# A change to a kernel

A Trainium2 kernel in raw Bass. Each change is traced through the code before it is run; then its result is given, and at the end why.

## The inputs

From the reference program:

~~~python
kernel_name = 'mk_lm_tower_d1_tok_ids768_r4_78b94b'
~~~

The reference program's inputs, by name, type and shape:

~~~text
x: int32 [16, 128]
mask_BS_i1_0: int32 [16, 128]
L0_tok_word_emb: float32 [50257, 192]
L0_tok_pos_emb: float32 [512, 192]
L0_tok_type_emb: float32 [2, 192]
L0_tok_ln_gamma: float32 [192]
L0_tok_ln_beta: float32 [192]
L0_attn_w_qkv: float32 [576, 192]
L0_attn_w_proj: float32 [192, 192]
L0_attn_b_proj: float32 [192]
L0_ffn_Wsc: float32 [192, 4]
L0_ffn_bsc: float32 [4]
L0_ffn_W1c: float32 [4, 192, 768]
L0_ffn_b1c: float32 [4, 768]
L0_ffn_W2c: float32 [4, 768, 192]
L0_ffn_b2c: float32 [4, 192]
L0_ffn_Wsu: float32 [192, 4]
L0_ffn_bsu: float32 [4]
L0_ffn_W1u: float32 [4, 192, 768]
L0_ffn_b1u: float32 [4, 768]
L0_ffn_W2u: float32 [4, 768, 192]
L0_ffn_b2u: float32 [4, 192]
~~~

## The kernel

This version passes the check below. Parts that the changes do not touch are left out, as marked.

~~~python
from contextlib import ExitStack
import concourse.bass as bass
from concourse import mybir
F32 = mybir.dt.float32
F16 = mybir.dt.float16
BF16 = mybir.dt.bfloat16
I32 = mybir.dt.int32
ALU = mybir.AluOpType
ACT = mybir.ActivationFunctionType
AX = mybir.AxisListType.X
ds = bass.ds
P = 128
SEQS = 16
NT = SEQS
N = NT * P
D = 192
D2 = D - P
DX = 2 * P
# ... lines 19 to 21 left out
CH = HEADS // RG
QC = CH * P
F = 768
FC = F // P
E = 4
CAP = N // E
LAG = 6
# ... lines 29 to 32 left out
XS = 2.0 ** 11
VS = 2.0 ** -3
UN = 1.0 / (XS * XS)
# ... lines 36 to 44 left out
def upto(engine, semaphore, count):
    if not isinstance(count, int) or count > 0:
        engine.wait_ge(semaphore, count)
def clip(count, most):
    return min(count, most) if isinstance(count, int) else count
def within(i, n):
    return not isinstance(i, int) or 0 <= i < n
def build(nc, ids, types, word, pos, type_emb, gamma, beta, wqkvp, b_proj,
          wr, wexp, b1, b2, xrows, out):
    with ExitStack() as ctx:
        def sb(name, shape, dt):
            return ctx.enter_context(nc.sbuf_tensor(name, shape, dt))
        def sem(name):
            return ctx.enter_context(nc.semaphore(name))
        ident = sb("ident", [P, P], F32)
        before = sb("before", [P, P], F16)
# ... lines 61 to 78 left out
        bproj_sb = sb("bproj_sb", [P, D], F32)
        wr_sb = sb("wr_sb", [P, 2, 2 * E], F32)
        b1_sb = sb("b1_sb", [P, 2 * E, FC], F32)
        b2_sb = sb("b2_sb", [P, 2 * E, D], F32)
        AC = 2 * QC + D + D
        w_hi = sb("w_hi", [P, AC], F16)
        w_lo = sb("w_lo", [P, AC], F16)
        w_mix = sb("w_mix", [P, AC], F16)
        w_tmp = sb("w_tmp", [P, AC], F16)
# ... lines 88 to 94 left out
        row_xs = sb("row_xs", [P, P], F16)
        bias_h = sb("bias_h", [P, 2, D], F16)
        bias_rows = sb("bias_rows", [P, D], F16)
        stats = sb("stats", [P, 3, 6], F32)
        mv = sb("mv", [P, 2, 3, 2], F32)
        vare = sb("vare", [P, 3], F32)
        rstd = sb("rstd", [P, 2, 3], F32)
        xn = sb("xn", [P, 2, DX], F32)
# ... lines 103 to 106 left out
        q_sb = sb("q_sb", [P, 2, QC], F32)
        k_sb = sb("k_sb", [P, 2, QC], F32)
        v_sb = sb("v_sb", [P, 2, HEADS, 2 * HD], F32)
        o_t = sb("o_t", [P, QC], F32)
# ... lines 111 to 121 left out
        x2t = sb("x2t", [P, 2, P], F32)
# ... lines 123 to 146 left out
        late = sb("late", [P, 3, NT, E], F32)
        dropped = sb("dropped", [P, NT], F32)
        ohx = sb("ohx", [P, NT + 1, E], F16)
        ends = sb("ends", [P, 3, 2 * E], F32)
        ge = sb("ge", [P, TC, E - 1], F32)
        tile_e = sb("tile_e", [P, TC], F32)
        pos2 = sb("pos2", [P, NT, E], F32)
        pos3 = sb("pos3", [P, NT, E], F32)
# ... lines 155 to 160 stand in the diff
        scale_c = scale[:, :].rearrange("p (i r) -> p i r", r=2)[:, :, 0]
        st = stage
        bias_f = st[:, 2 * AC:2 * AC + 2 * D].rearrange("p (a d) -> p a d", a=2)
        bias_m = st[:, 2 * AC + 2 * D:2 * AC + 4 * D].rearrange("p (a d) -> p a d", a=2)
        oh_s = st[:, 0:N // 2].bitcast(F16).rearrange("p (t s) -> p t s", t=NT)
        at0 = N // 2 + 3 * F
        oh_t = st[:, at0:at0 + NT * TC].rearrange("p (i t) -> p i t", i=NT)
        oh_m = st[:, at0 + NT * TC:at0 + 2 * NT * TC].bitcast(F16).rearrange("p (i a t) -> p i a t", i=NT, a=2)
# ... lines 169 to 175 left out
        act = st[:, N // 2:N // 2 + 2 * F].rearrange("p (a f) -> p a f", a=2)
        bank = ctx.enter_context(nc.psum_tensor("bank", [P, 8, 512], F32))
        V_BANK, X2_BANK, T_BANK, Q_BANK = 4, 5, 6, 7
        s_ids, s_emb, s_small, s_wqkv, s_biases, s_b2 = sem("s_ids"), sem("s_emb"), sem("s_small"), sem("s_wqkv"), sem("s_biases"), sem("s_b2")
        s_exp = [sem("s_exp0"), sem("s_exp1")]
        s_exp2 = sem("s_exp2")
        s_word = [sem(f"s_word{n}") for n in range(4)]
# ... lines 183 to 185 left out
        s_const, s_pconst, s_types, s_pt = sem("s_const"), sem("s_pconst"), sem("s_types"), sem("s_pt")
        s_bproj, s_add, s_e, s_zero = sem("s_bproj"), sem("s_add"), sem("s_e"), sem("s_zero")
        s_dconst = sem("s_dconst")
        s_whi, s_wsplit, s_ehi, s_esplit = sem("s_whi"), sem("s_wsplit"), sem("s_ehi"), sem("s_esplit")
        s_warm = sem("s_warm")
        s_st = [sem(f"s_st{n}") for n in range(3)]
        s_mv = [sem(f"s_mv{n}") for n in range(3)]
# ... lines 193 to 199 stand in the diff
        s_max = [sem(f"s_max{r}") for r in range(RG)]
        s_P = [sem(f"s_P{r}") for r in range(RG)]
        s_PT = [sem(f"s_PT{r}") for r in range(RG)]
        s_PTe = [sem(f"s_PTe{r}") for r in range(RG)]
        s_OT, s_OB = sem("s_OT"), sem("s_OB")
        s_O, s_rd, s_att = sem("s_O"), sem("s_rd"), sem("s_att")
        s_xn2 = sem("s_xn2")
        s_X2, s_x2t, s_lg = sem("s_X2"), sem("s_x2t"), sem("s_lg")
# ... lines 208 to 215 left out
        s_w1 = sem("s_w1")
        s_XT, s_xhi, s_xlo = sem("s_XT"), sem("s_xhi"), sem("s_xlo")
        s_H = [sem("s_H0"), sem("s_H1")]
        s_g = [sem("s_g0"), sem("s_g1")]
        s_Y, s_yb, s_y = sem("s_Y"), sem("s_yb"), sem("s_y")
        N_CONST = 11
        wide = lambda t: t.rearrange("p t d -> p (t d)")
# ... lines 223 to 229 stand in the diff
                experts[0:1, ds(first, n)], engines=[engine], min_val=0, max_val=2 * E - 1,
                skip_runtime_bounds_check_because="a count of E - 1 comparisons, plus 0 or E")[1]
            for m in range(n):
                found[first + m] = got[m]
        block = ctx.enter_context(nc.Block())
        @block.sync
        def _(sp):
            sp.dma_start(ids_sb[:, :], ids).then_inc(s_ids, 16)
# ... lines 238 to 248 stand in the diff
                upto(sp, s_esplit, 2 * (x - 1))
# ... lines 250 to 255 stand in the diff
                if at_step.get(i - 1, 0) in (1, 3):
                    load_first(at_step[i - 1] // 2 + 2)
                if within(i - 1, 4 * E) and i % 2 == 1:
                    load_second((i - 1) // 2)
                n = i - 3
                if within(n, NT):
                    sp.wait_ge(s_h2, n + 1)
                    upto(sp, s_out0, 16 * n)
                    sp.dma_start(out[ds(n * P, P), :], h2[:, n % 2, :]).then_inc(s_out0, 16)
                n = i - 4
                if within(n, NT):
                    sp.wait_ge(s_xn2, n + 1)
                    upto(sp, s_x, 32 * n)
                    sp.dma_start(xrows[ds(n * P, P), 0:D], xn2[:, n % 2, 0:D]).then_inc(s_x, 16)
                    sp.dma_start(xrows[ds(n * P, P), D:DX], xn2[:, n % 2, P:D]).then_inc(s_x, 16)
            each_step(body)
            sp.dma_start(wide(b2_sb[:, :, :]), b2.broadcast_to([P, 2 * E * D])).then_inc(s_b2, 16)
# ... lines 273 to 275 left out
        def _(pool):
# ... lines 277 to 286 left out
            pool.memset(low_rows[P // 2:P, :], XS).then_inc(s_const, 1)
            pool.wait_ge(s_const, 4)
            pool.iota(low_heads_i[:, :], pattern=[[0, 1]], base=0, channel_multiplier=1).then_inc(s_const, 1)
            def word_rows(n):
                pool.indirect_dma_start(
                    out=h[:, n, :], out_offset=None, in_=word,
                    in_offset=bass.IndirectOffsetOnAxis(ap=ids_sb[:, n:n + 1], axis=0)).then_inc(s_word[n % 4], 16)
            def embedding(n):
                pool.wait_ge(s_word[n % 4], 16 * (n // 4 + 1))
                pool.tensor_tensor(h[:, n, :], h[:, n, :], pos_sb[:, :], ALU.add).then_inc(s_add, 1)
            def roots(n):
                upto(pool, s_mv[0], clip(n + 1, NT))
                upto(pool, s_mv[1], clip(n, NT))
                upto(pool, s_mv[2], n - LAG + 1)
                pool.tensor_scalar(vare[:, :], mv[:, n % 2, :, 1], EPS, None, ALU.add).then_inc(s_ve, 1)
                upto(pool, s_h, clip(n - 1, NT))
                pool.wait_ge(s_ve, n + 1)
                pool.tensor_tensor(rstd[:, n % 2, :], vare[:, :], minus_half[:, :], ALU.pow).then_inc(s_rs, 1)
            def first_norm(n):
                pool.wait_ge(s_rs, n + 2)
                upto(pool, s_T, n - 1)
                at = (n + 1) % 2
                for lo, to in ((0, 0), (P, D)):
                    pool.tensor_scalar(xn[:, n % 2, to:to + D - lo], h[:, n, lo:], mv[:, at, 1, 0:1], rstd[:, at, 1:2],
                                       ALU.subtract, ALU.mult).then_inc(s_xn, 1)
            def second_norm(n):
                pool.wait_ge(s_rs, n + LAG + 1)
                upto(pool, s_X2, n - 1)
                upto(pool, s_x, 32 * (n - 1))
                at = (n + LAG) % 2
                pool.tensor_scalar(xn2[:, n % 2, 0:D], h2[:, n % 2, :], mv[:, at, 2, 0:1], rstd[:, at, 2:3],
                                   ALU.subtract, ALU.mult).then_inc(s_xn2, 1)
            pool.wait_ge(s_ids, 16)
# ... lines 320 to 333 stand in the diff
                    first_norm(i + 3)
                if 3 <= i + 7 < NT:
                    word_rows(i + 7)
                if within(i - 2, NT):
                    second_norm(i - 2)
                if within(i + 6, NT):
                    embedding(i + 6)
            each_step(body)
            pool.wait_ge(s_pperm_in, 1)
            pool.tensor_tensor(oh_m[:, :, 1, 0:TC], oh_t[:, :, 0:TC],
                               scale_c.unsqueeze(2).broadcast_to([P, NT, TC]), ALU.mult).then_inc(s_pperm, 1)
# ... lines 345 to 353 left out
            def scatter(o):
# ... lines 355 to 360 left out
                pool.indirect_dma_start(
                    out=out, out_offset=bass.IndirectOffsetOnAxis(ap=idx_out[:, o:o + 1], axis=0),
                    in_=y[:, o % YB, :], in_offset=None, bounds_check=N - 1, oob_is_err=False,
                    compute_op=ALU.add).then_inc(s_scatter[o % YB], 16)
# ... lines 365 to 374 left out
        def _(act_e):
            act_e.wait_ge(s_wqkv, 32)
            act_e.wait_ge(s_const, 5)
            act_e.activation(w_hi[:, :], st[:, 0:AC], ACT.Copy, scale=XS).then_inc(s_whi, 1)
            act_e.activation(w_tmp[:, :], st[:, AC:2 * AC], ACT.Copy, scale=low_rows[:, :]).then_inc(s_whi, 1)
# ... lines 380 to 382 left out
            def piece_hi(n):
                x = n // 2
                act_e.wait_ge(s_exp[x % 2], 16 * (x // 2 + 1))
                if n % 2 == 0:
                    act_e.activation(e_w[:, x, 0:F], w1_f[:, x % 2, 0:F], ACT.Copy, scale=XS).then_inc(s_ehi, 1)
# ... lines 388 to 391 left out
            def queries(n):
                if within(n, NT):
                    act_e.wait_ge(s_Q, n + 1)
                    act_e.activation(q_sb[:, n % 2, :], bank[:, Q_BANK, 0:QC], ACT.Copy,
# ... lines 396 to 404 left out
            def turned(n, r):
                if within(n, NT):
                    act_e.wait_ge(s_PT[r], n + 1)
                    upto(act_e, s_O, n)
                    act_e.activation(probs_t[:, r, :, :].rearrange("p c k -> p (c k)"),
                                     bank[:, r, 0:QC], ACT.Copy).then_inc(s_PTe[r], 1)
            def rows_hi(n):
                if within(n, NT + 3):
                    act_e.wait_ge(s_T, n + 1)
                    upto(act_e, s_VY, n)
                    lo, hi = (0 if within(n, NT) else DX), (2 * DX if within(n - 3, NT) else DX)
                    act_e.activation(t_hi[:, lo:hi], bank[:, T_BANK, lo:hi], ACT.Copy, scale=XS).then_inc(s_Thi, 1)
# ... lines 417 to 423 stand in the diff
                if within(n, NT):
                    act_e.wait_ge(s_O, n + 1)
                    upto(act_e, s_OB, n)
                    act_e.activation(o_t[:, :], bank[:, Q_BANK, 0:QC], ACT.Copy).then_inc(s_OT, 1)
            def halves_hi(i):
                if i in at_step:
                    piece_hi(at_step[i])
# ... lines 431 to 449 left out
            def expert_hi(t):
                act_e.wait_ge(s_XT, t + 1)
                upto(act_e, s_H[1], t - 1)
                act_e.activation(xg_hi[:, t % 2, :], bank[:, 4, 0:DX], ACT.Copy,
                                 scale=XS).then_inc(s_xhi, 1)
# ... lines 455 to 458 left out
            for t in range(TT):
# ... lines 460 to 468 left out
                for half in range(2):
                    act_e.wait_ge(s_H[half], t + 1)
                    for f in range(half * 3, half * 3 + 3):
                        ins = act_e.activation(
# ... lines 473 to 475 left out
                            scale=UN)
                    ins.then_inc(s_g[half], 1)
        @block.vector
        def _(dve):
            stt = dve.scalar_tensor_tensor
# ... lines 481 to 485 left out
            dve.tensor_scalar(low_heads[:, :], low_heads_i[:, :], UN * SCORE / HD, None, ALU.mult).then_inc(s_dconst, 1)
            dve.memset(mv[:, :, :, :].rearrange("p a m c -> p (a m c)"), 1.0).then_inc(s_zero, 1)
            for n in range(2):
                dve.memset(xn2[:, n, D:DX], 1.0).then_inc(s_zero, 1)
            dve.wait_ge(s_emb, 16 * 3)
            dve.tensor_tensor(pos_sb[:, :], pos_sb[:, :], ty[:, 0, :], ALU.add).then_inc(s_pt, 1)
            dve.tensor_tensor(ty[:, 1, :], ty[:, 1, :], ty[:, 0, :], ALU.subtract).then_inc(s_pt, 1)
            dve.tensor_copy(types_f[:, :], types_sb[:, :]).then_inc(s_types, 1)
# ... lines 494 to 510 stand in the diff
                dve.tensor_tensor(bias_f[:, 1, :], bias_f[:, 1, :], bias_h[:, 1, :], ALU.subtract).then_inc(s_bias, 1)
# ... lines 512 to 524 stand in the diff
                    dve.wait_ge(ready, n + 1)
                    dve.bn_stats(out=stats[:, m, :], in_=source).then_inc(s_st[m], 1)
            def bn_aggr(m, n, at, used, count):
                if within(n, NT):
                    upto(dve, used, count)
                    dve.wait_ge(s_st[m], n + 1)
                    dve.bn_aggr(out=mv[:, at, m, :], in_=stats[:, m, :]).then_inc(s_mv[m], 1)
            def piece_lo(n):
# ... lines 533 to 535 left out
                stt(out=e_w[:, x, F + n % 2 * F:2 * F + n % 2 * F], in0=w1_f[:, x % 2, n % 2 * F:(n % 2 + 1) * F],
                    scalar=XS, in1=high, op0=ALU.mult, op1=ALU.subtract).then_inc(s_esplit, 1)
            def maxima(n, r):
                if within(n, NT):
                    dve.wait_ge(s_S[r // 2], n + 1)
                    upto(dve, s_P[r], n)
                    dve.tensor_reduce(negmax[:, r, :], bank[:, r, 0:QC].rearrange("p (c k) -> p c k", c=CH),
                                      AX, ALU.max, negate=True).then_inc(s_max[r], 1)
            def type_rows(n):
                if within(n, NT):
                    dve.wait_ge(s_add, n + 1)
                    stt(out=h[:, n, :], in0=ty[:, 1, :], scalar=types_f[:, n:n + 1], in1=h[:, n, :], op0=ALU.mult,
                        op1=ALU.add).then_inc(s_e, 1)
            def scaled(n):
                if within(n, NT):
# ... lines 551 to 553 left out
                    stt(out=h[:, n, :], in0=h[:, n, :], scalar=mv[:, n % 2, 0, 0:1], in1=gamma_sb[:, :],
                        op0=ALU.subtract, op1=ALU.mult).then_inc(s_hg, 1)
            def embedded(n):
                if within(n, NT):
                    dve.wait_ge(s_rs, n + 1)
                    dve.wait_ge(s_hg, n + 1)
                    stt(out=h[:, n, :], in0=h[:, n, :], scalar=rstd[:, n % 2, 0:1], in1=beta_sb[:, :],
                        op0=ALU.mult, op1=ALU.add).then_inc(s_h, 1)
            def rows_lo(n):
                if within(n, NT + 3):
                    dve.wait_ge(s_Thi, n + 1)
                    lo, hi = (0 if within(n, NT) else DX), (2 * DX if within(n - 3, NT) else DX)
                    stt(out=t_lo[:, lo:hi], in0=bank[:, T_BANK, lo:hi], scalar=XS, in1=t_hi[:, lo:hi],
                        op0=ALU.mult, op1=ALU.subtract).then_inc(s_Tlo, 1)
            def keys_out(n):
                if within(n, NT):
                    dve.wait_ge(s_K, n + 1)
                    upto(dve, s_S[RG - 1], n - 1)
                    dve.tensor_scalar(k_sb[:, n % 2, :], bank[:, T_BANK, 0:QC], UN, None, ALU.mult).then_inc(s_k, 1)
            def values_out(n):
                if within(n, NT):
                    dve.wait_ge(s_VY, n + 1)
                    upto(dve, s_O, n - 1)
                    dve.tensor_scalar(v_sb[:, n % 2, :, 0:HD],
                                      bank[:, V_BANK, 0:D].rearrange("p (h e) -> p h e", h=HEADS),
                                      UN * VS, None, ALU.mult).then_inc(s_v, 1)
            def normalised(n):
                if within(n, NT):
                    dve.wait_ge(s_OB, n + 1)
                    o = bank[:, X2_BANK, 0:QC].rearrange("p (h e) -> p h e", h=HEADS)
# ... lines 584 to 586 left out
                    for h0, at in ((0, 0), (P // HD, D)):
                        g = HEADS - h0
                        dve.tensor_tensor(att[:, at:at + g * HD].rearrange("p (h e) -> p h e", h=g),
                                          o[:, h0:HEADS, 0:HD], rden[:, h0:HEADS, :].broadcast_to([P, g, HD]),
                                          ALU.mult).then_inc(s_att, 1)
            def residual(n):
                if within(n, NT):
                    dve.wait_ge(s_VY, n + 4)
                    upto(dve, s_out0, 16 * (n - 1))
                    upto(dve, s_xn2, n - 1)
                    stt(out=h2[:, n % 2, :], in0=bank[:, V_BANK, D:2 * D], scalar=UN / VS,
# ... lines 598 to 606 stand in the diff
            def maxima(n, r):
                if within(n, NT):
                    dve.wait_ge(s_S[r], n + 1)
                    upto(dve, s_P[r], n)
                    dve.tensor_reduce(negmax[:, r, :], bank[:, r, 0:QC].rearrange("p (c k) -> p c k", c=CH),
                                      AX, ALU.max, negate=True).then_inc(s_max[r], 1)
            def stats_of_e(n):
                bn_stats(0, h[:, n % NT, :], s_e, n)
            def stats_of_h(n):
# ... lines 616 to 625 stand in the diff
                normalised(i - 1)
                type_rows(i + 4)
                scaled(i + 3)
                halves_lo(i)
                embedded(i + 3)
                stats_of_e(i + 4)
                stats_of_h(i + 3)
                residual(i - 2)
# ... lines 634 to 647 stand in the diff
                for ins in written:
                    ins.then_inc(s_r, 1)
                count[0] += len(written)
                dve.wait_ge(s_r, count[0])
            by_router = logits[:, :, :].rearrange("p i (r e) -> p (i r) e", r=2)
            spread = lambda t, n: t.unsqueeze(2).broadcast_to([P, n, E])
            in_order = lambda t, n: t.unsqueeze(1).broadcast_to([P, n, E])
            common = pmax[:, :].rearrange("p (i r) -> p i r", r=2)[:, :, 0]
# ... lines 656 to 659 left out
            own(dve.memset(ohx[:, NT, :], 0.0),
                dve.memset(passed[:, 0, :, STEPS], 0.0),
                dve.memset(ends[:, :, 0:E], 0.0))
            dve.wait_ge(s_const, N_CONST)
            dve.wait_ge(s_lg, NT)
            own(dve.tensor_reduce(top[:, :], by_router, AX, ALU.max))
            dve.tensor_tensor(lg[:, :, :], by_router, spread(top[:, :], R2), ALU.subtract).then_inc(s_shifted, 1)
            dve.wait_ge(s_shifted, 1)
            own(stt(out=chosen[:, :, :], in0=lg[:, :, :], scalar=0.0, in1=in_order(ranked[:, :], R2),
                    op0=ALU.is_ge, op1=ALU.mult))
            own(dve.tensor_reduce(first[:, :], chosen[:, :, :], AX, ALU.max))
            dve.tensor_tensor(ohx[:, 0:NT, :], chosen_c, spread(first_c, NT), ALU.is_equal).then_inc(s_ohx, 1)
            own(dve.tensor_tensor(oh[:, :, :], chosen[:, :, :], spread(first[:, :], R2), ALU.is_equal))
            dve.wait_ge(s_ex, 1)
            own(dve.tensor_reduce(den[:, :], ex[:, :, :], AX, ALU.add),
                dve.tensor_reduce(ex_max[:, :], ex[:, :, :], AX, ALU.max))
            def probabilities_1():
# ... lines 677 to 684 stand in the diff
                own(stt(out=late[:, 0, :, :], in0=bank[:, 7, 0:NT * E].rearrange("p (i e) -> p i e", e=E),
                        scalar=float(CAP), in1=rkx[:, 0:NT, :], op0=ALU.is_ge, op1=ALU.mult),
                    dve.tensor_tensor(late[:, 1, :, :], under[:, :, :], oh_r[:, :, 0, :], ALU.mult))
                own(dve.tensor_tensor(late[:, 2, :, :], late[:, 0, :, :], late[:, 1, :, :], ALU.add))
                own(dve.tensor_reduce(dropped[:, :], late[:, 2, :, :], AX, ALU.add))
                dve.tensor_tensor(ohx[:, 0:NT, :], oh_r[:, :, 1, :], spread(dropped[:, :], NT),
                                  ALU.mult).then_inc(s_ohx, 1)
            def route_kept():
                dve.wait_ge(s_ohx, 2)
                own(dve.tensor_reduce(valid[:, :], ohx[:, 0:NT, :], AX, ALU.add))
                own(dve.tensor_tensor(tokv[:, :], token1[:, :], valid[:, :], ALU.mult),
                    dve.tensor_tensor(scv[:, :], scale_r[:, :, 1], valid[:, :], ALU.mult))
            pre = bank[:, 7, 0:NT * E].rearrange("p (i e) -> p i e", e=E)
            def route_ranks(u):
                dve.wait_ge(s_pre, u + 1)
                own(dve.tensor_tensor(pos3[:, :, :], pre, ohx[:, 0:NT, :], ALU.mult),
                    dve.tensor_tensor(held[:, :, :], bank[:, 7, NT * E:(NT + 1) * E].unsqueeze(2).broadcast_to([P, E, NT]),
                                      iota_r[:, :].unsqueeze(1).broadcast_to([P, E, NT]), ALU.is_gt))
                with nc.allow_low_precision(reason="sums of one whole number and zeros"):
                    own(dve.tensor_reduce(ends[:, 0, E:], held[:, :, :], AX, ALU.add),
                        dve.tensor_reduce(slot_i[:, 0, :], pos3[:, :, :], AX, ALU.add))
# ... lines 706 to 712 stand in the diff
                with nc.allow_low_precision(reason="sums of one whole number and zeros"):
                    own(dve.tensor_reduce(slot_i[:, 1, :], pos3[:, :, :], AX, ALU.add))
                own(dve.tensor_scalar(slot_hi[:, :], slot_i[:, 1, :], 7, None, ALU.logical_shift_right))
            def route_experts(u):
                n_t, t0 = (TC, 0) if u == 0 else (TU, TC)
                own(dve.tensor_tensor(ge[:, 0:n_t, :], iota_t[:, 0:n_t].unsqueeze(2).broadcast_to([P, n_t, E - 1]),
                                      ends[:, 2, E:2 * E - 1].unsqueeze(1).broadcast_to([P, n_t, E - 1]), ALU.is_ge))
                own(dve.tensor_reduce(tile_e[:, 0:n_t], ge[:, 0:n_t, :], AX, ALU.add))
                own(dve.tensor_scalar(experts[0:1, t0:t0 + n_t], tile_e[0:1, 0:n_t], float(E * u), None, ALU.add))
            def one_hot_hi(u):
                n_t = TC if u == 0 else TU
                ins = dve.tensor_tensor(oh_t[:, :, 0:n_t], slot_hi[:, :].unsqueeze(2).broadcast_to([P, NT, n_t]),
                                        iota_t[:, 0:n_t].unsqueeze(1).broadcast_to([P, NT, n_t]), ALU.is_equal)
                if u == 0:
                    ins.then_inc(s_pperm_in, 1)
                    dve.wait_ge(s_pperm_in, 1)
# ... lines 729 to 735 stand in the diff
                                         value.unsqueeze(2).broadcast_to([P, NT, n_t]), ALU.mult)
            def route_out(u):
                n_t, t0 = (TC, 0) if u == 0 else (TU, TC)
                dve.wait_ge(s_inv, u + 1)
                dve.tensor_scalar(idx_in[:, t0:t0 + n_t], bank[:, 7, 256:256 + n_t], -1.0, 0.0, ALU.add,
                                  ALU.max).then_inc(s_route, 1)
                own(dve.tensor_copy(inv[:, :, 0:n_t],
                                    bank[:, 7, 256:256 + 2 * n_t].rearrange("p (a t) -> p a t", a=2)))
                own(dve.tensor_scalar(empty[:, 0:n_t], inv[:, 0, 0:n_t], 0.0, float(2 * N), ALU.is_equal, ALU.mult),
                    dve.tensor_copy(slot_scale[:, t0:t0 + n_t], inv[:, 1, 0:n_t]))
                own(stt(out=out_f[:, 0:n_t], in0=inv[:, 0, 0:n_t], scalar=-1.0, in1=empty[:, 0:n_t],
                        op0=ALU.add, op1=ALU.add))
                dve.tensor_copy(idx_out[:, t0:t0 + n_t], out_f[:, 0:n_t]).then_inc(s_route_out, 1)
            probabilities_1()
            probabilities_2()
# ... lines 751 to 756 stand in the diff
            route_experts(0)
            route_out(0)
            def thresholds(level):
                now, old = level % 2, (level - 1) % 2
                if level > 0:
                    dve.wait_ge(s_cnt, level)
                    own(stt(out=passed[:, old, :, 0:STEPS],
                            in0=bank[:, 6, 0:E * STEPS].rearrange("p (e m) -> p e m", e=E), scalar=float(CAP),
                            in1=cand[:, old, :, :], op0=ALU.is_ge, op1=ALU.mult))
                    own(dve.tensor_reduce(passed[:, now, :, STEPS], passed[:, old, :, :], AX, ALU.max))
                if level < LEVELS:
                    own(stt(out=cand[:, now, :, :], in0=iota_m[:, :].unsqueeze(1).broadcast_to([P, E, STEPS]),
                            scalar=2.0 ** (-3 - 4 * level),
                            in1=passed[:, now, :, STEPS:].broadcast_to([P, E, STEPS]), op0=ALU.mult, op1=ALU.add))
                    dve.tensor_tensor(above[:, now, :, :].rearrange("p i (e m) -> p i e m", e=E),
                                      keys[:, :, :].unsqueeze(3).broadcast_to([P, NT, E, STEPS]),
                                      cand[:, now, :, :].unsqueeze(1).broadcast_to([P, NT, E, STEPS]),
                                      ALU.is_ge).then_inc(s_above, 1)
            def ranks_in():
                limit = passed[:, LEVELS % 2, :, STEPS].unsqueeze(1).broadcast_to([P, NT, E])
                own(dve.tensor_tensor(over[:, :, :], keys[:, :, :], limit, ALU.is_gt),
                    dve.tensor_tensor(same[:, :, :], keys[:, :, :], limit, ALU.is_equal),
                    dve.tensor_tensor(under[:, :, :], keys[:, :, :], limit, ALU.is_lt))
                own(dve.tensor_reduce(n_over[:, :], over[:, :, :].rearrange("p i e -> p e i"), AX, ALU.add))
                own(dve.tensor_copy(rkx[:, NT, :], n_over[:, :]))
                dve.tensor_tensor(rkx[:, 0:NT, :], same[:, :, :], oh_r[:, :, 0, :], ALU.mult).then_inc(s_rkx, 1)
# ... lines 783 to 785 left out
            def rows_lo(t):
                dve.wait_ge(s_xhi, t + 1)
                stt(out=xg_lo[:, t % 2, :], in0=bank[:, 4, 0:DX], scalar=XS,
                    in1=xg_hi[:, t % 2, :], op0=ALU.mult, op1=ALU.subtract).then_inc(s_xlo, 1)
            def rows_out(o):
# ... lines 791 to 794 left out
                dve.tensor_tensor(yb[:, :], bank[:, 5, 0:D], wide(b2_sb[:, ds(found[o], 1), :]), ALU.add).then_inc(s_yb, 1)
# ... lines 796 to 798 left out
                dve.tensor_scalar(y[:, o % YB, :], yb[:, :], slot_scale[:, o:o + 1], None, ALU.mult).then_inc(s_y, 1)
# ... lines 800 to 804 left out
            own(dve.tensor_tensor(keys[:, :, :], oh_r[:, :, 0, :], spread(common, NT), ALU.mult))
# ... lines 806 to 836 left out
        def _(pe):
            pe.wait_ge(s_const, 5)
            def transposed(b, at, rows):
                pe.transpose(bank[:, b, at:at + P], rows[:, 0:P], ident[:, :])
                return pe.transpose(bank[:, b, at + P:at + DX], rows[:, P:DX], ident[:, :])
            def five(out_ap, terms):
                for n, (lhs, rhs) in enumerate(terms):
                    ins = pe.matmul(out_ap, lhs, rhs, start=(n == 0), stop=(n == 4))
                return ins
            def parts(col, n):
                return w_hi[:, col:col + n], w_lo[:, col:col + n], w_mix[:, col:col + n]
# ... lines 848 to 865 left out
            def heads_of(base_col, b, done):
                for c in range(CH):
                    hi, lo, mix = parts(base_col + c * P, P)
                    ins = five(bank[:, b, c * P:(c + 1) * P],
                               ((hi, x0h), (lo, x0h), (hi, x0l), (mix, x1h), (mix, x1l)))
# ... lines 871 to 877 left out
            def embedded_t(n, first):
                if within(n, NT + 3):
                    if first:
                        upto(pe, s_k, clip(n, NT))
                        upto(pe, s_Tlo, n)
                    if within(n, NT):
                        pe.wait_ge(s_xn, 2 * n + 2)
                        ins = transposed(T_BANK, 0, xn[:, n % 2, :])
                        if not first or n < 3:
                            ins.then_inc(s_T, 1)
            def attended_t(n, first):
                if within(n, NT):
                    if first:
                        upto(pe, s_k, clip(n + 3, NT))
                        upto(pe, s_Tlo, n + 3)
                    pe.wait_ge(s_att, 2 * (n + 1))
                    ins = transposed(T_BANK, DX, att[:, :])
                    if not first or n + 3 >= NT:
                        ins.then_inc(s_T, 1)
# ... lines 897 to 903 stand in the diff
            def weighted(n):
                if within(n, NT):
                    for r in range(RG):
                        pe.wait_ge(s_PTe[r], n + 1)
                    pe.wait_ge(s_v, n + 2)
                    pe.wait_ge(s_q, clip(n + 2, NT))
                    upto(pe, s_OT, n)
# ... lines 911 to 916 left out
            def keys_of(n):
                if within(n, NT):
                    pe.wait_ge(s_Tlo, n + 1)
                    if n == 0:
                        pe.wait_ge(s_wsplit, 2)
                    heads_of(QC, T_BANK, s_K)
            def queries_of(n):
                if within(n, NT):
                    upto(pe, s_OT, n - 1)
                    heads_of(0, Q_BANK, s_Q)
            def turned_back(n):
# ... lines 928 to 941 stand in the diff
                                   ((x0h, hi), (x0h, lo), (x0l, hi), (x1h, mix), (x1l, mix)))
                    if within(m - 3, NT):
                        pe.wait_ge(s_Tlo, m + 1)
                        if m == 3:
                            pe.wait_ge(s_bias, 9)
                        hi, lo, mix = parts(2 * QC + D, D)
                        to = bank[:, V_BANK, D:2 * D]
                        pe.matmul(to, row_xs[:, :], bias_rows[:, :], start=True, stop=False)
# ... lines 950 to 973 stand in the diff
                keys_of(i + 1)
                turn(i, 0)
                turned_back(i - 1)
                queries_of(i + 1)
                turn(i, 1)
            each_step(body)
            def counts(of, done):
                at = bank[:, 7, 0:(NT + 1) * E]
                pe.matmul(at, before[:, :], of[:, :, :].rearrange("p i e -> p (i e)"), start=True, stop=False)
                for n in range(NT):
                    pe.matmul(bank[:, 7, (n + 1) * E:(NT + 1) * E], ones[:, :],
                              of[:, n:n + 1, :].broadcast_to([P, NT - n, E]), start=False, stop=False,
                              skip_group_check=True)
                ins = pe.matmul(at, ones[:, :], of[:, NT:, :].broadcast_to([P, NT + 1, E]), start=False, stop=True)
                ins.then_inc(done, 1)
            def invert(u):
# ... lines 990 to 993 left out
                at = bank[:, 7, 256:256 + 2 * n_t].rearrange("p (a t) -> p a t", a=2)
                for n in range(NT):
                    ins = pe.matmul(at, oh_s[:, n, :], oh_m[:, n, :, 0:n_t], start=(n == 0), stop=(n == NT - 1))
# ... lines 997 to 1011 left out
            for t in range(TT + 1):
# ... lines 1013 to 1032 left out
                if t < TT:
# ... lines 1034 to 1037 left out
                    for half in range(2):
                        upto(pe, s_g[half], t - 1)
                        for f in range(3 * half, 3 * half + 3):
                            hi, lo, mix = (w1[:, par, n * F + f * P:n * F + (f + 1) * P] for n in range(3))
                            ins = five(bank[:, 2 * par + half, (f % 3) * P:(f % 3 + 1) * P],
                                       ((hi, x0h), (lo, x0h), (hi, x0l), (mix, x1h), (mix, x1l)))
                        ins.then_inc(s_H[half], 1)
                if 0 <= t - 1:
# ... lines 1046 to 1048 left out
                    to = bank[:, 5, 0:D]
                    for c in range(FC):
                        ins = pe.matmul(to, act[:, 1 - par, c * P:(c + 1) * P],
# ... lines 1052 to 1054 left out
_ORDER = ["ids", "types", "word", "pos", "type_emb", "gamma", "beta", "wqkvp", "b_proj", "wr", "wexp", "b1", "b2"]
def kernel(**inputs):
# ... lines 1057 to 1069 left out
    laid["b_proj"] = a["L0_attn_b_proj"][None]
# ... lines 1071 to 1073 left out
    twice = [np.repeat(w[:, n * D:(n + 1) * D].reshape(D, HEADS, 1, HD), 2, axis=2).reshape(D, QC)
# ... lines 1075 to 1097 left out
~~~

## The check

Each version is built for the chip and then run in the instruction-level simulator with its race detector on. The run must end, and the outputs must be finite and agree with the reference within bounds. A version can fail by a data race, a semaphore race, a deadlock, NaN or inf, wrong values, a read of memory that it has not written, or a refusal by the build. The simulator fills memory that was never written with NaN and refuses most reads of bytes that still belong to an earlier tile.

## Change 1, to the kernel above

~~~diff
--- before.py
+++ after.py
@@ -155,6 +155,7 @@
         slot_i = sb("slot_i", [P, 2, NT], I32)
         slot_hi = sb("slot_hi", [P, NT], I32)
         slot_lo = sb("slot_lo", [P, NT], I32)
+        slot_lf = sb("slot_lf", [P, NT], F32)
         valid = sb("valid", [P, NT], F32)
         tokv = sb("tokv", [P, NT], F32)
         scv = sb("scv", [P, NT], F32)
@@ -193,7 +194,7 @@
         s_ve, s_rs = sem("s_ve"), sem("s_rs")
         s_hg, s_h, s_bias, s_xn = sem("s_hg"), sem("s_h"), sem("s_bias"), sem("s_xn")
         s_T, s_Thi, s_Tlo = sem("s_T"), sem("s_Thi"), sem("s_Tlo")
-        s_Q, s_K, s_VY, s_R = sem("s_Q"), sem("s_K"), sem("s_VY"), sem("s_R")
+        s_Q, s_K, s_VY = sem("s_Q"), sem("s_K"), sem("s_VY")
         s_q, s_k = sem("s_q"), sem("s_k")
         s_v, s_h2 = sem("s_v"), sem("s_h2")
         s_S = [sem(f"s_S{r}") for r in range(RG)]
@@ -223,7 +224,7 @@
         def each_step(body):
             for i in range(-9, NT + 9):
                 body(i)
-        at_step = {i: n for n, i in enumerate((-2, -1, 1, 3, 5, 7, 9, 11))}
+        at_step = {i: n for n, i in enumerate((1, 3, 5, 7, 9, 11, 13, 15))}
         at_tile = {i: 2 * E + n for n, i in enumerate((8, 11, 12, 13, 14, 15, 16, 17))}
         def lookup(engine, found, first, n):
             got = nc.values_load_multi_w_load_instructions(
@@ -238,11 +239,12 @@
             sp.dma_start(pos_sb[:, :], pos).then_inc(s_emb, 16)
             sp.dma_start(wide(ty[:, :, :]), type_emb.broadcast_to([P, 2 * D])).then_inc(s_emb, 16)
             sp.dma_start(types_sb[:, :], types).then_inc(s_emb, 16)
-            sp.dma_start(bproj_sb[:, :], b_proj.broadcast_to([P, D])).then_inc(s_bproj, 16)
             sp.dma_start(gamma_sb[:, :], gamma.broadcast_to([P, D])).then_inc(s_small, 16)
             sp.dma_start(beta_sb[:, :], beta.broadcast_to([P, D])).then_inc(s_small, 16)
+            sp.wait_ge(s_word[0], 16)
             sp.dma_start(st[:, 0:AC], wqkvp[0]).then_inc(s_wqkv, 16)
             sp.dma_start(st[:, AC:2 * AC], wqkvp[1]).then_inc(s_wqkv, 16)
+            sp.dma_start(bproj_sb[:, :], b_proj.broadcast_to([P, D])).then_inc(s_bproj, 16)
             sp.dma_start(wr_sb[:, :, :], wr).then_inc(s_biases, 16)
             sp.dma_start(b1_sb[:, :, :], b1).then_inc(s_biases, 16)
             def load_first(x):
@@ -250,6 +252,7 @@
                 sp.dma_start(w1_f[:, x % 2, :], wexp[:, x * WE:x * WE + 2 * F]).then_inc(s_exp[x % 2], 16)
             def load_second(x):
                 sp.dma_start(e_2[:, x, :], wexp[:, x * WE + 2 * F:(x + 1) * WE]).then_inc(s_exp2, 16)
+            sp.wait_ge(s_wqkv, 32)
             load_first(0)
             load_first(1)
             def body(i):
@@ -320,14 +323,28 @@
             word_rows(0)
             word_rows(1)
             word_rows(2)
+            pool.wait_ge(s_pt, 2)
+            pool.wait_ge(s_zero, 3)
+            embedding(0)
+            embedding(1)
+            roots(0)
+            embedding(2)
+            roots(1)
+            word_rows(3)
+            roots(2)
+            first_norm(1)
+            embedding(3)
+            word_rows(4)
+            word_rows(5)
+            embedding(4)
             for table, pattern, base, each in ((iota_s, [[1, P]], 0, 0), (iota_t, [[1, TC]], 0, 0),
                                                (token1, [[P, NT]], 1, 1), (iota_m, [[1, STEPS]], 1, 0),
                                                (ranked, [[-1, E]], E, 0), (iota_r, [[P, NT]], 0, 0)):
                 pool.iota(table[:, :], pattern=pattern, base=base, channel_multiplier=each,
                           allow_small_or_imprecise_dtypes=True).then_inc(s_const, 1)
-            pool.wait_ge(s_pt, 2)
-            pool.wait_ge(s_zero, 3)
             def body(i):
+                if i < -1:
+                    return
                 if within(i + 4, NT + LAG):
                     roots(i + 4)
                 if within(i + 3, NT):
@@ -417,7 +434,7 @@
             def second_rows(n):
                 if within(n, NT):
                     act_e.wait_ge(s_X2, n + 1)
-                    upto(act_e, s_R, n)
+                    upto(act_e, s_VY, n + 5)
                     act_e.activation(x2t[:, :, :].rearrange("p a t -> p (a t)"), bank[:, X2_BANK, 0:DX],
                                      ACT.Copy).then_inc(s_x2t, 1)
             def attended(n):
@@ -494,17 +511,24 @@
             dve.wait_ge(s_pt, 2)
             dve.wait_ge(s_types, 1)
             dve.wait_ge(s_zero, 3)
-            def projection_bias():
-                dve.wait_ge(s_bproj, 16)
-                dve.memset(row_xs[:, :], XS).then_inc(s_bias, 1)
-                dve.tensor_scalar(bias_f[:, 0, :], bproj_sb[:, :], VS / UN / XS, None, ALU.mult).then_inc(s_bias, 1)
-                dve.wait_ge(s_bias, 2)
-                dve.tensor_copy(bias_h[:, 0, :], bias_f[:, 0, :]).then_inc(s_bias, 1)
+            def projection_bias(part):
+                if part == 0:
+                    dve.wait_ge(s_bproj, 16)
+                    dve.memset(row_xs[:, :], XS).then_inc(s_bias, 1)
+                    dve.tensor_scalar(bias_f[:, 0, :], bproj_sb[:, :], VS / UN / XS, None, ALU.mult).then_inc(s_bias, 1)
+                    dve.wait_ge(s_bias, 2)
+                    dve.tensor_copy(bias_h[:, 0, :], bias_f[:, 0, :]).then_inc(s_bias, 1)
+                if part == 1:
+                    projection_bias_1()
+                if part == 2:
+                    projection_bias_2()
+            def projection_bias_1():
                 dve.wait_ge(s_bias, 3)
                 dve.tensor_tensor(bias_f[:, 1, :], bias_f[:, 0, :], bias_h[:, 0, :], ALU.subtract).then_inc(s_bias, 1)
                 dve.tensor_scalar(bias_m[:, 0, :], bias_h[:, 0, :], ident[:, 0:1], None, ALU.mult).then_inc(s_bias, 1)
                 dve.wait_ge(s_bias, 5)
                 dve.tensor_copy(bias_h[:, 1, :], bias_f[:, 1, :]).then_inc(s_bias, 1)
+            def projection_bias_2():
                 dve.wait_ge(s_bias, 6)
                 stt(out=bias_m[:, 1, :], in0=bias_h[:, 1, :], scalar=ident[:, 1:2], in1=bias_m[:, 0, :], op0=ALU.mult,
                     op1=ALU.add).then_inc(s_bias, 1)
@@ -512,13 +536,13 @@
                 dve.wait_ge(s_bias, 8)
                 stt(out=bias_rows[:, :], in0=bias_f[:, 1, :], scalar=ident[:, 2:3], in1=bias_m[:, 1, :], op0=ALU.mult,
                     op1=ALU.add).then_inc(s_bias, 1)
-            def split_lo():
+            def split_lo(a, b):
                 dve.wait_ge(s_whi, 1)
-                stt(out=w_lo[:, :], in0=st[:, 0:AC], scalar=XS, in1=w_hi[:, :], op0=ALU.mult,
+                stt(out=w_lo[:, a:b], in0=st[:, a:b], scalar=XS, in1=w_hi[:, a:b], op0=ALU.mult,
                     op1=ALU.subtract).then_inc(s_wsplit, 1)
-            def split_mix():
+            def split_mix(a, b):
                 dve.wait_ge(s_whi, 2)
-                stt(out=w_mix[:, :], in0=st[:, AC:2 * AC], scalar=XS, in1=w_tmp[:, :], op0=ALU.mult,
+                stt(out=w_mix[:, a:b], in0=st[:, AC + a:AC + b], scalar=XS, in1=w_tmp[:, a:b], op0=ALU.mult,
                     op1=ALU.subtract).then_inc(s_wsplit, 1)
             def bn_stats(m, source, ready, n):
                 if within(n, NT):
@@ -598,9 +622,9 @@
                         in1=h[:, n, :], op0=ALU.mult, op1=ALU.add).then_inc(s_h2, 1)
             def logits_out(n):
                 if within(n, NT):
-                    dve.wait_ge(s_R, n + 1)
+                    dve.wait_ge(s_VY, n + 6)
                     dve.tensor_copy(wide(logits[:, ds(n, 1), :]),
-                                    bank[:, X2_BANK, QC:QC + 2 * E]).then_inc(s_lg, 1)
+                                    bank[:, V_BANK, QC:QC + 2 * E]).then_inc(s_lg, 1)
             def halves_lo(i):
                 if i in at_step:
                     piece_lo(at_step[i])
@@ -616,10 +640,17 @@
                 bn_stats(1, h[:, n % NT, :], s_h, n)
             def stats_of_h2(n):
                 bn_stats(2, h2[:, n % 2, :], s_h2, n)
+            def first_rows():
+                dve.wait_ge(s_rs, 2)
+                for lo, to in ((0, 0), (P, D)):
+                    dve.tensor_scalar(xn[:, 0, to:to + D - lo], h[:, 0, lo:], mv[:, 1, 1, 0:1], rstd[:, 1, 1:2],
+                                      ALU.subtract, ALU.mult).then_inc(s_xn, 1)
             def body(i):
+                if i == -2:
+                    first_rows()
                 bn_aggr(2, i - 3, (i - 3 + LAG) % 2, s_xn2, i - 3 - 1)
+                maxima(i, 3)
                 logits_out(i - 5)
-                maxima(i, 3)
                 maxima(i, 2)
                 values_out(i)
                 keys_out(i + 1)
@@ -634,14 +665,17 @@
                 bn_aggr(1, i + 3, (i + 3 + 1) % 2, s_xn, 2 * (i + 3 - 1))
                 stats_of_h2(i - 2)
                 bn_aggr(0, i + 4, (i + 4) % 2, s_rs, i + 4 - 1)
+                if i == -2:
+                    split_lo(0, 2 * QC)
+                    split_mix(0, 2 * QC)
                 maxima(i + 1, 0)
                 rows_lo(i + 2)
                 maxima(i + 1, 1)
-                if i == -3:
-                    split_lo()
-                    split_mix()
-                if i == -1:
-                    projection_bias()
+                if i == -2:
+                    split_lo(2 * QC, AC)
+                    split_mix(2 * QC, AC)
+                if i in (-1, 0, 1):
+                    projection_bias(i + 1)
             each_step(body)
             count = [1]
             def own(*written):
@@ -677,8 +711,9 @@
                 own(dve.reciprocal(rec[:, :], den[:, :]))
             def probabilities_2():
                 own(dve.tensor_tensor(pmax[:, :], ex_max[:, :], rec[:, :], ALU.mult))
+            def probabilities_3():
                 own(dve.reciprocal(pm_rec[:, :], pmax[:, :]))
-            def probabilities_3():
+            def probabilities_4():
                 own(dve.tensor_tensor(scale[:, :], pmax[:, :], pm_rec[:, :], ALU.mult))
             def route_in():
                 dve.wait_ge(s_rank, 1)
@@ -706,7 +741,8 @@
                 own(dve.tensor_tensor(ends[:, 1, E:], ends[:, 0, E:], ends[:, 0, E - 1:2 * E - 1], ALU.add),
                     dve.tensor_scalar(slot_lo[:, :], slot_i[:, 0, :], P - 1, None, ALU.bitwise_and))
             def route_tiles(u):
-                own(dve.tensor_tensor(ends[:, 2, E:], ends[:, 1, E:], ends[:, 1, E - 2:2 * E - 2], ALU.add))
+                own(dve.tensor_tensor(ends[:, 2, E:], ends[:, 1, E:], ends[:, 1, E - 2:2 * E - 2], ALU.add),
+                    dve.tensor_copy(slot_lf[:, :], slot_lo[:, :]))
                 own(stt(out=pos2[:, :, :], in0=in_order(ends[:, 2, E - 1:2 * E - 1], NT),
                         scalar=float(P), in1=pre, op0=ALU.mult, op1=ALU.add))
                 own(dve.tensor_tensor(pos3[:, :, :], pos2[:, :, :], ohx[:, 0:NT, :], ALU.mult))
@@ -729,7 +765,7 @@
                 else:
                     own(ins)
             def one_hot_lo():
-                return dve.tensor_tensor(oh_s[:, :, :], slot_lo[:, :].unsqueeze(2).broadcast_to([P, NT, P]),
+                return dve.tensor_tensor(oh_s[:, :, :], slot_lf[:, :].unsqueeze(2).broadcast_to([P, NT, P]),
                                          iota_s[:, :].unsqueeze(1).broadcast_to([P, NT, P]), ALU.is_equal)
             def one_hot_of(a, value, n_t):
                 return dve.tensor_tensor(oh_m[:, :, a, 0:n_t], oh_t[:, :, 0:n_t],
@@ -751,6 +787,7 @@
             route_ranks(0)
             route_tiles(0)
             probabilities_3()
+            probabilities_4()
             one_hot_hi(0)
             one_hot_of(0, token1[:, :], TC)
             one_hot_lo().then_inc(s_perm, 1)
@@ -897,7 +934,7 @@
             def second_t(n):
                 if within(n, NT):
                     pe.wait_ge(s_xn2, n + 1)
-                    upto(pe, s_lg, n)
+                    upto(pe, s_x2t, n)
                     pe.wait_ge(s_att, 2 * clip(n + 3, NT))
                     ins = transposed(X2_BANK, 0, xn2[:, n % 2, :])
                     ins.then_inc(s_X2, 1)
@@ -928,14 +965,16 @@
                 if within(n, NT):
                     pe.wait_ge(s_OT, n + 1)
                     upto(pe, s_x2t, n - 2)
-                    upto(pe, s_lg, n - 3)
                     for c in range(CH):
                         ins = pe.transpose(bank[:, X2_BANK, c * P:(c + 1) * P], o_t[:, c * P:(c + 1) * P], ident[:, :])
                     ins.then_inc(s_OB, 1)
             def values_of(m):
-                if within(m, NT + 3):
+                if within(m, NT + 5):
                     upto(pe, s_v, clip(m, NT) + 1)
                     upto(pe, s_h2, clip(m - 3, NT))
+                    upto(pe, s_lg, m - 5)
+                    if m == 0:
+                        pe.wait_ge(s_wsplit, 4)
                     if within(m, NT):
                         hi, lo, mix = parts(2 * QC, D)
                         ins = five(bank[:, V_BANK, 0:D],
@@ -950,24 +989,20 @@
                         for lhs, rhs in ((a0h, hi), (a0h, lo), (a0l, hi), (a1h, mix)):
                             pe.matmul(to, lhs, rhs, start=False, stop=False)
                         ins = pe.matmul(to, a1l, mix, start=False, stop=True)
+                    if within(m - 5, NT):
+                        if m == 5:
+                            pe.wait_ge(s_biases, 16 * 2)
+                        pe.wait_ge(s_x2t, m - 4)
+                        at = bank[:, V_BANK, QC:QC + 2 * E]
+                        pe.matmul(at, x2t[:, 0, :], wr_sb[:, 0, :], start=True, stop=False)
+                        ins = pe.matmul(at, x2t[:, 1, :], wr_sb[:, 1, :], start=False, stop=True)
                     ins.then_inc(s_VY, 1)
-            def router(n):
-                if within(n, NT):
-                    if n == 0:
-                        pe.wait_ge(s_biases, 16 * 2)
-                    pe.wait_ge(s_x2t, n + 1)
-                    upto(pe, s_lg, n)
-                    pe.wait_ge(s_att, 2 * clip(n + 4, NT))
-                    at = bank[:, X2_BANK, QC:QC + 2 * E]
-                    pe.matmul(at, x2t[:, 0, :], wr_sb[:, 0, :], start=True, stop=False)
-                    pe.matmul(at, x2t[:, 1, :], wr_sb[:, 1, :], start=False, stop=True).then_inc(s_R, 1)
             def body(i):
                 turn(i - 1, 3)
                 turn(i - 1, 2)
                 values_of(i)
                 embedded_t(i + 1, True)
                 attended_t(i - 2, False)
-                router(i - 5)
                 scores(i)
                 second_t(i - 4)
                 weighted(i - 1)
~~~

### Trace

1. The hunks, in order.
   - `slot_lf` [P, NT] F32 is added (64 bytes a partition).
   - `s_R` goes.
   - `at_step` moves from steps -2..11 to 1..15.
   - SP waits on `s_word[0]` before the wqkv loads, loads `bproj_sb` after them, and waits `s_wqkv` 32 before `load_first`.
   - The Pool prologue is unrolled and its body starts at i = -1; the six iotas come later.
   - `second_rows` waits `s_VY` n+5.
   - `projection_bias` becomes three parts; the weight split becomes column pieces.
   - `logits_out` reads V_BANK (4), after `maxima(i, 3)`.
   - `first_rows` on DVE writes `xn[:, 0]`.
   - The probabilities are split again; `slot_lf` feeds `one_hot_lo`.
   - `second_t` and `turned_back` lose `s_lg`; `router` moves into `values_of`.

2. SP. Could `wait_ge(s_word[0], 16)` block what Pool needs? `word_rows(0)` follows `pool.wait_ge(s_ids, 16)`, and ids, pos, types and gamma are issued earlier on SP. Word row 4 reuses the semaphore, but is issued after `embedding(0)` has waited for 16, so 16 is row 0 alone. No cycle.

3. `at_step`. Piece n=1 is at step 3, so SP loads x=2 at i=4, waiting `s_esplit` 2, which DVE gives at step 3. Piece 3 is at step 7, and x=3 loads at i=8 waiting for 4. Could SP's wait stop outputs that DVE needs first? `residual(3)` at DVE step 5 needs `s_out0` 32, from SP i=4; DVE step 3 needs only earlier stores. Pieces 4 and 6, at steps 9 and 13, follow their loads. `load_second` keeps its own indices.

4. Pool coverage. The prologue does embeddings 0-4, roots 0-2, first_norm 1 and word rows 0-5. The body at i=-1 does roots(3), first_norm(2), word row 6 and embedding(5). First_norm 0 is on DVE, so each index occurs once. Circular waits? `roots(0)` needs `s_mv[0]` 1, from DVE body -4 with `s_add` 1. `roots(1)` needs body -3 with `s_add` 2 and `s_rs` 1. `roots(2)` needs body -2, whose `type_rows(2)` wants `s_add` 3; embedding(2) precedes roots(1). Body -1 wants `s_add` 4; embedding(3) itself waits only for word row 3, issued before it, and stands behind `first_norm(1)`, ready at `s_rs` 3. The chain advances. The printed early constant waits in ACT and PE are for 5; DVE's wait for 11 is in routing, so the late iotas do no harm there.

5. `first_rows`: `s_xn` now has two incrementing engines. Can Pool's `first_norm(1)` satisfy PE's `wait_ge(s_xn, 2)` before row 0 is written? `first_norm(1)` waits `s_rs` 3, hence roots(2), hence `s_mv[1]` 2. That increment is `bn_aggr(1, 1)` in DVE body -2, after `first_rows` at the head of that body. The Trainium skill states that VectorE's queue is strict FIFO, so DVE's two increments precede Pool's. The value 2 always belongs to row 0.

6. Its operands. `h[:, 0]` and `mv[:, 1, 1]` reach it through `s_rs` 2, since roots(1) waits `s_mv[1]` 1, after statistics of the finished row. `rstd[:, 1]` is rewritten by roots(3), which waits `s_h` 2; `embedded(1)` follows `first_rows` on DVE. `bn_aggr(1, 2)` rewrites `mv[:, 1, 1]` after `s_xn` 2. `xn[:, 0]` is rewritten by first_norm(2) after `s_T` 1. Columns 0:192 and 192:256 are both filled.

7. Weight pieces. At i=-2 the first two pieces cover 0:2QC, giving `s_wsplit` 2, all that `keys_of(0)` and `queries_of(0)` use. `rows_lo(0)` then waits for PE's step -1 transpose, which needs no weights. The last pieces give 4, and `values_of(0)` waits for 4. Bias counts are 3, 6 and 9; the internal waits 2, 3, 5, 6 and 8 match. Part 2 ends DVE body 1, before PE `values_of(3)` asks for 9; body 1's `rows_lo(3)` needs only PE step 2.

8. Router in V_BANK. The columns are 0:192, 192:384 and QC:QC+8. With QC = 384 (two copies of D columns, from the `twice` reshape) they are disjoint and end at 392. The skill says a first matmul clears the bank's bits but not data; each group ends before the next opens, so nothing is lost. Overwrite and bank conflict: `values_of(m)` waits `s_v` m+1, `s_h2` m-3 and `s_lg` m-5, so the readers of pass m-1 are finished: values m-1, residual m-4, logits m-6. At m=19 and 20 only the router defines `ins`; total `s_VY` is 21. `logits_out(15)` waits 21 at i=20, within the range to 24.

9. Does `values_of(m)` waiting `s_x2t` m-4 close a cycle on ACT? PE step i+1 would need `second_rows(i-4)` before it produces T(i+2), which `rows_hi(i+2)` consumes. ACT's body order is left out. But `turned_back(i-1)` at PE step i already waits `s_x2t` i-3, before step i+1, so that order holds already; tail T indices end at i=16, where `turned_back(15)` still runs. The new `s_VY` n+5 wait is met by `values_of(n+4)`, earlier on PE than `second_t(n)`; it also protects x2t from its reader, router n-1. DVE: `maxima(i, 3)` needs `scores(i)`, after `values_of(i)`, whose `s_lg` i-5 came one body earlier.

10. X2_BANK without logits. `second_t(n)` waits `s_x2t` n and attention up to n+2. `turned_back(n)` waits `s_x2t` n-2, and `attended_t(n-1)` earlier in that PE step waits `s_att` 2n, ending the previous normalisation's read. No bank 5 reader is uncovered.

11. Routing. `slot_lo` is written in an `own` batch that waits; `route_tiles` then copies it to F32, exact below 128, and waits again before `one_hot_lo`. The second round's call order is left out, so only u=0 is confirmed. `probabilities_3` writes `pm_rec`, `probabilities_4` reads it after a wait, and `scale` exists before `one_hot_hi` signals Pool. No printed use of `s_R` remains.

12. Weighing. No printed line yields a certain or possible fault. The riskiest access is `first_rows` sharing `s_xn` with Pool, closed by roots(2) waiting on `s_mv[1]` 2. Next is the router's `s_x2t` wait, closed by `turned_back`. The left-out ACT body and second routing round leave some doubt. The forecast is a pass.

Verdict before the run: it passes the check (chance of passing: 79 in 100).

### Result

The version passed the check. It also gave the right result on a Trainium2 chip.

## Why change 1 passed

A near version deadlocked:

~~~text
DeadlockException: Deadlock detected!
simulate(): machine quiescent with 5 timeline(s) still parked — deadlock:
  Core 0: PE is stuck at I-5795 (EventSemaphore, just before kernel.py:997): s_biases (Sem104) is 32 and must be >= 48. Everything found on this core that adds to it has run; SP I-63 (DMACopy, kernel.py:249) is the last in program order.
  Core 0: PL is stuck at I-351 (EventSemaphore, just before kernel.py:304): s_mv0 (Sem141) is 8 and must be >= 9. DVE I-3619 (BNStatsAggregate, kernel.py:555) would add 1, but comes 6 instructions after I-3610, where DVE is stuck; 7 more instructions would add to it.
[cut]
~~~

From that version to this one:

~~~diff
--- before.py
+++ after.py
@@ -992,5 +992,5 @@
                     if within(m - 5, NT):
                         if m == 5:
-                            pe.wait_ge(s_biases, 16 * 3)
+                            pe.wait_ge(s_biases, 16 * 2)
                         pe.wait_ge(s_x2t, m - 4)
                         at = bank[:, V_BANK, QC:QC + 2 * E]
~~~

The router's two matmuls move into `values_of`, and their one-time wait for the weight load moves with them: it now stands under `if m == 5:` as `pe.wait_ge(s_biases, 16 * 2)`. It is the first thing PE meets on the router branch, so a count that SP never reaches stops PE for good.

Two loads add to this semaphore: `wr_sb` and `b1_sb`, 16 each, so 32. `bproj_sb`, which the change moves just before them, signals `s_bproj`, and `b2_sb` signals `s_b2`. The Trainium skill says a DMA increments its semaphore by 16 and that only the full count means the data has landed. The wait for 32 therefore covers both loads and is reachable.

The near version waited for `16 * 3`. Its message says `s_biases` is 32 and must be >= 48, and that everything adding to it has run, SP I-63 being the last. The parked Pool and DVE then likely follow from PE stopping.

The rule, that a wait must not exceed the sum of its increments, is settled by the code and confirmed by the message. The kernel before the change had the same `16 * 2` in `router` at `n == 0`. The rest of the move holds because `values_of(m)` first waits `s_v`, `s_h2` and `s_lg`, so earlier V_BANK readers are done, and `s_x2t` m-4.

The trace in hindsight. The forecast was right. Steps 8 and 9 carried the router move: bank 4 readers, columns 384 to 392, a total of 21 for `s_VY`, and the `s_x2t` ordering. They recount correctly. In step 9, "tail T indices end at i=16" counts by the T(i+2) that PE step i+1 produces: `attended_t(15)` at PE step 17 gives T index 18, the last. The ordering holds there, since `values_of(17)` waits `s_x2t` 13 and `turned_back(15)` at i=16 already waited for 13.

No step counted the relocated `s_biases` wait against its two loads, the spot where the near version hung. Step 9 rested partly on the left-out ACT body and step 11 left the second routing round open; the passing runs settle both for this version.

To carry over. When a block with a one-time load wait is moved into another function, recount that wait against the DMAs that increment its semaphore, as well as checking the waits for the new bank and its readers.
